# A change to a kernel

A Trainium2 kernel in raw Bass. Each change is traced through the code before it is run; then its result is given, and at the end why.

## The inputs

From the reference program:

~~~python
kernel_name = 'mk_conv_seq_d2_conv_nchw128_6e939a'
~~~

The reference program's inputs, by name, type and shape:

~~~text
x: float32 [4, 128, 64, 64]
L0_conv_ln1_w: float32 [128]
L0_conv_ln1_b: float32 [128]
L0_conv_qkv_w: float32 [384, 128]
L0_conv_proj_w: float32 [128, 128]
L0_conv_proj_b: float32 [128]
L0_conv_ln2_w: float32 [128]
L0_conv_ln2_b: float32 [128]
L0_conv_fc1_w: float32 [256, 128]
L0_conv_fc1_b: float32 [256]
L0_conv_fc2_w: float32 [128, 256]
L0_conv_fc2_b: float32 [128]
L1_conv_conv_w: float32 [128, 128, 3, 3]
L1_conv_conv_b: float32 [128]
L1_conv_gn_w: float32 [128]
L1_conv_gn_b: float32 [128]
L1_conv_in_proj_w: float32 [64, 16]
L1_conv_conv1d_w: float32 [32, 1, 4]
L1_conv_conv1d_b: float32 [32]
L1_conv_x_proj_w: float32 [33, 32]
L1_conv_dt_proj_w: float32 [32, 1]
L1_conv_dt_proj_b: float32 [32]
L1_conv_A_log: float32 [32, 16]
L1_conv_D: float32 [32]
L1_conv_out_proj_w: float32 [16, 32]
~~~

## The kernel

This version passes the check below. Parts that the changes do not touch are left out, as marked.

~~~python
from contextlib import ExitStack
import numpy as np
import concourse.bass as bass
from concourse import mybir
F32 = mybir.dt.float32
F16 = mybir.dt.float16
BF16 = mybir.dt.bfloat16
ALU = mybir.AluOpType
ACT = mybir.ActivationFunctionType
AX = mybir.AxisListType
C = 128
HEADS, HD = 4, 32
SIDE = 64
PAD = SIDE + 2
N = SIDE * SIDE
TC = 512
NCH = N // TC
ROWS = TC // SIDE
NJ = HEADS * NCH
# ... lines 20 to 22 left out
NB = 8
GROUPS_J = 6
# ... lines 25 to 35 left out
def consumed(J, u):
    last = (u + NB) // 3 + 1 if u < NB else GROUPS_J + (u - NB) // 3 + 1
    return J * GROUPS_J + last
START = 1
TWO = 2
L, F, E, ST_N, DCONV = 8, 16, 32, 16, 4
RB = 4
NM = N // TC
SLOTS = 11
# ... lines 45 to 53 stand in the diff
RAW = {"conv1d": 256, "dt_row": 128}
def build(nc, x_in, consts_in, raw_in, out, B):
    at, pos, raw_at, raw_pos = {}, 0, {}, 0
    for k, width in WIDTHS.items():
        at[k] = pos
# ... lines 59 to 62 left out
    with ExitStack() as ctx:
        sb = lambda name, shape, dt=F32: ctx.enter_context(nc.sbuf_tensor(name, shape, dt))
        sems = lambda names: [ctx.enter_context(nc.semaphore("s_" + name)) for name in names.split()]
# ... lines 66 to 73 left out
        def take(shape, dt=F32):
            size = int(np.prod(shape)) // (1 if dt == F32 else 2)
            assert used[0] + size <= ARENA, (used[0] + size, ARENA)
            a = arena[:, used[0]:used[0] + size]
            used[0] += size
            if dt != F32:
                a = a.bitcast(dt)
            if len(shape) == 2:
                a = a.rearrange("p (a b) -> p a b", a=shape[0])
            elif len(shape) == 3:
                a = a.rearrange("p (a b c) -> p a b c", a=shape[0], b=shape[1])
            return a
# ... lines 86 to 90 left out
        acc = take([2, 1024])
        osb, lns, rcp = take([TC]), take([TC]), take([TC])
        onrm = take([TC])[0:96, :]
        mx, cneg = take([TILES]), take([4])
        chi, clo = take([128], F16)[0:4, :], take([128], F16)[0:4, :]
        pcur = take([128])[0:96, :]
        used[0] = at_p
        xc, sq, rstd, z, xln = (take([2, TC]) for _ in range(5))
        lnv = take([TC])
        at_final = used[0]
        used[0] = 0
        xln2, hid = take([N]), take([4, TC])
        used[0] = 0
# ... lines 104 to 111 stand in the diff
        prod, cb = take([2, RB * ST_N]), take([2 * RB])
        gs, gsums = take([8]), take([NM])
        used[0] = 0
        raw = take([raw_pos])
        used[0] = at_final
        fin = take([N])
        xr = x
        ps = ctx.enter_context(nc.psum_tensor("ps", [128, 8, TC], F32))
        w = lambda k: cst[:, at[k]:at[k] + WIDTHS[k]]
        vec = lambda k: cst[:, at["vecs"] + VECS.index(k):at["vecs"] + VECS.index(k) + 1]
        s_cst, s_raw, s_x0, s_x, s_out = sems("cst raw x0 x out")
        s_prep, s_fill = sems("prep fill")
        s_mean, s_xc, s_sq, s_var, s_ln, s_rstd, s_z, s_xln = sems("mean xc sq var ln rstd z xln")
        s_qk, s_q1, s_q2, s_v, s_v1 = sems("qk q1 q2 v v1")
        s_sm, s_red, s_cneg, s_ct, s_chi, s_clo, s_cdma = sems("sm red cneg ct chi clo cdma")
        s_st, s_p32, s_pair, s_acc, s_pv, s_oev = sems("st p32 pair acc pv oev")
# ... lines 128 to 135 stand in the diff
        MEAN, VAR, QK, VB = 0, 1, 2, 6
        ST, SM, OB, TB = 0, 4, 6, 7
        FC1, FC2 = 2, 6
        YB, BB = 4, 5
        BANK = {"conv": 6, "turn": 7, "x0": 6, "x1": 7, "z0": 6, "z1": 7, "d0": 6, "d1": 7, "c": 6, "y0": 7,
                "u0": 6, "u1": 7, "y1": 6, "o": 7}
# ... lines 142 to 144 left out
        def front_read(M, what):
            return TWO + M * len(FRONT) + FRONT.index(what) + 1
        def back_read(M, what):
            return TWO + (M + 2) * len(BACK) + BACK.index(what) + 1
        def slot(t, par):
            return {1: 8, 4: 9, 5: 10}[t] if par and t in (1, 4, 5) else t
# ... lines 151 to 193 left out
        def heads(eng, body):
            body(0, 0, True, True, True)
            for h in range(HEADS):
                lo, hi = max(h * NCH, 1), min((h + 1) * NCH, NJ - 2)
# ... lines 198 to 202 left out
        def _(pe):
            def mean(i, L):
                pe.wait_ge(s_xc, START + L)
                nc.tensor.matmul(ps[:, MEAN, :], w("mean"), x[:, ds(i * TC, TC)],
                                 start=True, stop=True).then_inc(s_mean, 1)
            def var(par, L):
                pe.wait_ge(s_sq, L + 1)
                pe.wait_ge(s_ln, START + L)
                nc.tensor.matmul(ps[:, VAR, :], w("mean"), sq[:, par, :],
                                 start=True, stop=True).then_inc(s_var, 1)
            def project(par, K, which):
                for h in range(HEADS):
                    k = h + (HEADS if which == "wk" else 0)
                    pe.wait_ge(s_q2, K + k + 1)
                    nc.tensor.matmul(ps[0:96, QK + h, :], w(which)[:, 96 * h:96 * h + 96], xln[:, par, :],
                                     start=True, stop=True).then_inc(s_qk, 1)
            pe.wait_ge(s_cst, 16)
            pe.wait_ge(s_prep, 5)
            pe.sem_inc(s_pv, GROUPS_J)
            for q in (s_proj, s_fc2):
                pe.sem_inc(q, START)
            pe.sem_inc(s_sum, 3)
            pe.sem_inc(s_bw, len(BACK))
            pe.sem_inc(s_fc2, TWO - START)
            with pe.Fori(0, B) as b:
                pe.wait_ge(s_x0, (b + 1) * 16)
# ... lines 229 to 231 left out
                def qkv(i, par, more):
# ... lines 233 to 241 left out
                    pe.wait_ge(s_v1, START + b * NCH + i)
                    for t in range(4):
                        mm = nc.tensor.matmul(ps[:, VB, 128 * t:128 * t + 128], xln[:, par, 128 * t:128 * t + 128],
                                              w("wv"), start=True, stop=True)
                    mm.then_inc(s_v, 1)
# ... lines 247 to 252 left out
                def scores(j, u, head):
# ... lines 254 to 257 left out
                    for t in range(2):
                        mm = nc.tensor.matmul(ps[:, ST + 2 * (u % 2) + t, :],
# ... lines 260 to 262 left out
                def pv_round(j, h, r):
# ... lines 264 to 274 left out
                    mm = nc.tensor.matmul(ps[96:128, OB, :], w("ones"), acc[:, g % 2, TC * (r % 2):TC * (r % 2) + TC],
# ... lines 276 to 334 left out
                def fc1(i, par):
                    G = G0 + i
                    pe.wait_ge(s_xln, L2 + i + 1)
                    pe.wait_ge(s_gelu, 2 * G + START)
                    for n in range(2):
                        nc.tensor.matmul(ps[:, FC1 + 2 * par + n, :], w("w1")[:, 128 * n:128 * n + 128],
                                         xln2[:, ds(i * TC, TC)], start=True, stop=True).then_inc(s_fc1, 1)
                fc1(0, 0)
                def mlp(i, par, more):
# ... lines 344 to 346 left out
                    pe.wait_ge(s_gelu, 2 * G + 2 + START + 2)
                    pe.wait_ge(s_x2, START + G)
                    for n in range(2):
                        mm = nc.tensor.matmul(ps[:, FC2, :], w("w2")[:, 128 * n:128 * n + 128],
                                              hid[:, 2 * par + n, :], start=(n == 0), stop=(n == 1))
# ... lines 352 to 367 stand in the diff
                    pe.wait_ge(s_br, back_read(M - 3, "o"))
                    for r in range(RB):
                        mm = nc.tensor.transpose(ps[:, BANK["turn"], 128 * r:128 * r + 128],
                                                 yc[:, 128 * r:128 * r + 128], w("ident"))
                    mm.then_inc(s_fw, 1)
                def xi_half(S, n):
                    pe.wait_ge(s_fr, front_read(M0 + S, "turn"))
                    for t in range(4 * n, 4 * n + 4):
                        for r in range(RB):
                            mm = nc.tensor.matmul(ps[32 * r:32 * r + 32, BANK[f"x{n}"], 128 * (t % 4):128 * (t % 4) + 128],
                                                  w("xi")[:, 32 * t:32 * t + 32], yT[:, 128 * r:128 * r + 128],
                                                  start=True, stop=True)
                    mm.then_inc(s_fw, 1)
                def z_pair(S, n):
                    pe.wait_ge(s_fr, front_read(M0 + S, f"x{n}"))
                    for r in range(2):
                        rows = ps[:, BANK[f"z{n}"], :].rearrange("p (t r e) -> p t r e", t=L, r=2)[:, :, r, :]
                        mm = nc.tensor.matmul(rows, yT[:, 256 * n + 128 * r:256 * n + 128 * r + 128],
                                              w("z").rearrange("p (t e) -> p t e", t=L), start=True, stop=True)
                    mm.then_inc(s_fw, 1)
                def dt_half(S, par, n):
                    pe.wait_ge(s_fr, front_read(M0 + S, f"z{n}"))
                    nc.tensor.matmul(ps[:, BANK[f"d{n}"], :], w("dt"), xcT[:, par, TC * n:TC * n + TC],
                                     start=True, stop=True).then_inc(s_fw, 1)
                def bc_columns(S, par, bank, lo):
                    some = w("bc").rearrange("p (r k) -> p r k", r=RB)[:, :, lo:lo + ST_N]
                    for t in range(L):
                        mm = nc.tensor.matmul(ps[:, bank, 64 * t:64 * t + 64].rearrange("p (r n) -> p r n", r=RB),
                                              xcT[:, par, 128 * t:128 * t + 128], some, start=True, stop=True)
# ... lines 397 to 402 stand in the diff
                    bc_columns(S, par, BB, 0).then_inc(s_b, 1)
                def turn_u(S, n):
                    M = M0 + S
                    if n == 0:
                        pe.wait_ge(s_u, M + 1)
                        pe.wait_ge(s_fr, front_read(M, "c"))
                    else:
                        pe.wait_ge(s_br, back_read(M - 2, "y0"))
                    for t in range(4):
                        at = TC * n + 128 * t
                        mm = nc.tensor.transpose(ps[:, BANK[f"u{n}"], 128 * t:128 * t + 128], uT[:, at:at + 128], w("ident"))
                    mm.then_inc(s_fw, 1)
                def decay_rates(S, par, t):
                    M = M0 + S
                    if t == 1:
                        pe.wait_ge(s_dt, START + M + 1)
                        pe.wait_ge(s_mul, START + M * 14)
                    else:
                        pe.wait_ge(s_add, M * 12 + 2 * (t - 1))
                    for r in range(RB):
                        mm = nc.tensor.matmul(ps[:, r, :], dtT[32 * r:32 * r + 32, par, 128 * t:128 * t + 128],
                                              negA[32 * r:32 * r + 32, :, :].rearrange("p n e -> p (n e)"),
                                              start=True, stop=True)
                        if r % 2 == 1:
                            mm.then_inc(s_da, 1)
                def direct(S, par, half):
                    M = M0 + S
                    pe.wait_ge(s_gate, 3 + 2 * M + half)
                    if half == 0:
                        pe.wait_ge(s_ucb, START + M + 1)
                    for t in range(4):
                        nc.tensor.matmul(ps[:, YB, 128 * t:128 * t + 128],
                                         xcT[:, par, TC * half + 128 * t:TC * half + 128 * t + 128], w("D"),
                                         start=(t == 0), stop=False)
# ... lines 437 to 446 stand in the diff
                    for n in range(lo, hi):
                        for at, some in runs:
                            k = len(some)
                            of = H[:, at:at + k, :].rearrange("p s (q n e) -> p s q n e", q=RB, n=ST_N)[:, :, :, n, :]
# ... lines 451 to 470 stand in the diff
                        mm = nc.tensor.transpose(ps[:, BANK[f"y{n}"], 128 * t:128 * t + 128], ymc[:, at:at + 128], w("ident"))
                    mm.then_inc(s_bw, 1)
                def out_project(S, has_front):
                    M = M0 + S
                    pe.wait_ge(s_br, back_read(M, "y1"))
                    if has_front:
                        pe.wait_ge(s_fr, front_read(M + 2, "u1"))
                    rows = ps[:, BANK["o"], :].rearrange("p (r t f) -> p r t f", r=RB, t=L)
                    for t in range(L):
                        mm = nc.tensor.matmul(rows[:, :, t, :], ymT[:, 128 * t:128 * t + 128],
# ... lines 481 to 487 stand in the diff
                for n in range(2):
                    z_pair(0, n)
                for n in range(2):
                    dt_half(0, 0, n)
                c_columns(0, 0)
                b_columns(0, 0)
                for n in range(2):
                    turn_u(0, n)
                decay_rates(0, 0, 1)
                def scan_block(S, par, first, last):
# ... lines 498 to 556 stand in the diff
                nc.tensor.matmul(ps[:, GB, 0:NM], w("group"), gsums[:, :], start=True, stop=True).then_inc(s_gmm, 1)
                pe.wait_ge(s_gsq, b + 1)
                nc.tensor.matmul(ps[:, GB, 0:1], w("group"), gs[:, 2:3], start=True, stop=True).then_inc(s_gvv, 1)
        @block.scalar
        def _(act):
            def square(par, L):
                act.wait_ge(s_xc, START + L + 1)
                nc.scalar.activation(sq[:, par, :], xc[:, par, :], ACT.Square).then_inc(s_sq, 1)
            def inverse_deviation(par, L):
                act.wait_ge(s_var, L + 1)
                nc.scalar.activation(lnv[:, :], ps[:, VAR, :], ACT.Ln, bias=vec("eps")).then_inc(s_ln, 1)
                act.wait_ge(s_ln, START + L + 1)
                nc.scalar.activation(rstd[:, par, :], lnv[:, :], ACT.Exp, scale=-0.5).then_inc(s_rstd, 1)
            act.wait_ge(s_cst, 16)
            for q in (s_ln, s_oev, s_gelu, s_v1):
                act.sem_inc(q, START)
            act.sem_inc(s_gelu, 2)
            act.sem_inc(s_fr, TWO)
            act.sem_inc(s_br, TWO + 2 * len(BACK))
            nc.scalar.activation(expA[:, :], w("A"), ACT.Exp).then_inc(s_prep, 1)
            act.wait_ge(s_prep, 5)
            with act.Fori(0, B) as b:
                L0 = b * 2 * NCH
                nc.scalar.preload_act_table_set("natural_log_exp_and_others")
                square(0, L0)
                inverse_deviation(0, L0)
                def qkv(i, par, more):
                    L = L0 + i
# ... lines 585 to 634 left out
                def mlp(i, par, more):
                    G = b * NCH + i
                    act.wait_ge(s_fc2, START + G)
                    for n in range(2):
                        act.wait_ge(s_fc1, 2 * G + n + 1)
                        nc.scalar.activation(hid[:, 2 * par + n, :], ps[:, FC1 + 2 * par + n, :], ACT.Gelu,
                                             bias=vec(f"fc1_b{n}")).then_inc(s_gelu, 1)
                chunks(act, mlp)
                M0 = b * NM
                def front(S, what):
                    act.wait_ge(s_fw, (M0 + S) * len(FRONT) + FRONT.index(what) + 1)
                    return ps[:, BANK[what], :]
                def conv_rows(S):
                    act.wait_ge(s_dt, START + M0 + S)
                    nc.scalar.activation(yc[:, :], front(S, "conv"), ACT.Identity, bias=vec("conv_b")).then_inc(s_fr, 1)
                def turned_rows(S):
                    nc.scalar.activation(yT[:, :], front(S, "turn"), ACT.Copy).then_inc(s_fr, 1)
                def silus(S, par):
                    for n in range(2):
                        nc.scalar.activation(xcT[:, par, TC * n:TC * n + TC], front(S, f"x{n}"), ACT.Silu,
                                             bias=vec("conv1d_b")).then_inc(s_fr, 1)
                    if not (isinstance(S, int) and S < 4):
                        act.wait_ge(s_gate, 2 * (M0 + S) - 3)
                    for n in range(2):
                        to = gates_of(S).rearrange("p (t x) -> p t x", t=L)[:, :, 64 * n:64 * n + 64]
# ... lines 660 to 673 stand in the diff
                def c_rows(S, par):
                    act.wait_ge(s_hc, 14 * (M0 + S) + 1)
                    nc.scalar.activation(csb[:, par, :], front(S, "c"), ACT.Copy).then_inc(s_fr, 1)
                def u_rows(S, par):
                    for n in range(2):
                        nc.scalar.activation(us[:, par, TC * n:TC * n + TC], front(S, f"u{n}"), ACT.Copy).then_inc(s_fr, 1)
                def decays(S, t):
                    for pair in range(2):
                        act.wait_ge(s_da, (M0 + S) * 14 + 2 * (t - 1) + pair + 1)
                        nc.scalar.activation(decay(pair), decay(pair), ACT.Exp).then_inc(s_ex, 1)
                def back(S, what):
                    act.wait_ge(s_bw, len(BACK) + (M0 + S) * len(BACK) + BACK.index(what) + 1)
                    return ps[:, BANK[what], :]
                def gated_rows(S, n):
                    nc.scalar.activation(ymT[:, TC * n:TC * n + TC], back(S, f"y{n}"), ACT.Copy).then_inc(s_br, 1)
                def out_rows(S):
                    nc.scalar.activation(xr[:, ds(S * TC, TC)], back(S, "o"), ACT.Copy,
                                         accum_out=gsums[:, ds(S, 1)]).then_inc(s_br, 1)
# ... lines 692 to 698 stand in the diff
                decays(0, 1)
                def scan_block(S, par, first, last):
                    other = 1 - par
                    decays(S, 2)
                    if not last:
                        conv_rows(S + 1)
                    decays(S, 3)
                    if not last:
                        turned_rows(S + 1)
                    decays(S, 4)
                    if not last:
# ... lines 710 to 730 stand in the diff
                gated_rows(NM - 1, 1)
                out_rows(NM - 1)
                nc.scalar.preload_act_table_set("natural_log_exp_and_others")
                act.wait_ge(s_br, back_read(M0 + NM - 1, "o"))
                act.wait_ge(s_gmu, b + 1)
                nc.scalar.activation(fin[:, :], xr[:, :], ACT.Square, bias=gs[:, 1:2],
                                     accum_out=gs[:, 2:3]).then_inc(s_gsq, 1)
                act.wait_ge(s_gvv, b + 1)
                nc.scalar.activation(gs[:, 3:4], ps[:, GB, 0:1], ACT.Ln, bias=vec("eps")).then_inc(s_gln, 1)
# ... lines 740 to 742 left out
                for n in range(4):
                    nc.scalar.activation(fin[:, 1024 * n:1024 * n + 1024], xr[:, 1024 * n:1024 * n + 1024], ACT.Silu,
                                         scale=gs[:, 5:6], bias=gs[:, 6:7]).then_inc(s_gxp, 1)
        @block.vector
        def _(dve):
# ... lines 748 to 754 left out
            dve.sem_inc(s_q2, 4)
            dve.sem_inc(s_red, 2)
            dve.sem_inc(s_tbfree, 1)
            for q in (s_xc, s_on, s_x2, s_mul, s_dbx):
                dve.sem_inc(q, START)
            dve.sem_inc(s_gate, 3)
            dve.wait_ge(s_cst, 16)
            dve.wait_ge(s_raw, 16)
            r = lambda k: raw[:, raw_at[k]:raw_at[k] + RAW[k]]
            nc.vector.memset(x2[:, :, :], 0.0).then_inc(s_prep, 1)
            nc.vector.tensor_tensor(w("xi"), w("xi"), r("conv1d"), ALU.mult).then_inc(s_prep, 1)
            nc.vector.tensor_tensor(w("dt"), w("dt"), r("dt_row"), ALU.mult).then_inc(s_prep, 1)
            dve.wait_ge(s_prep, 4)
            nc.vector.tensor_tensor(negA[:, :, :], expA[:, :].unsqueeze(2).broadcast_to([128, ST_N, E]),
                                    w("mask").unsqueeze(1).broadcast_to([128, ST_N, E]), ALU.mult).then_inc(s_prep, 1)
            dve.wait_ge(s_prep, 5)
            with dve.Fori(0, B) as b:
                L0 = b * 2 * NCH
                centre(0, 0, L0)
                normalise(0, L0)
                def qkv(i, par, more):
                    L = L0 + i
                    K = (b * NCH + i) * 2 * HEADS
                    if more:
                        centre(i + 1, 1 - par, L + 1)
                    for k in range(2 * HEADS):
# ... lines 781 to 785 left out
                        low = st[r:r + 32, ds(i * TC + h * N, TC)]
# ... lines 787 to 866 left out
                M0 = b * NM
                def inputs(S, par, t):
# ... lines 869 to 875 left out
                    for pair in range(2):
                        nc.vector.tensor_tensor(rows_n_e(states(t, par, pair)), over_n(us[:, par, :], t, pair),
                                                over_e(ps[:, BB, :], t, pair), ALU.mult).then_inc(s_dbx, 1)
                def decayed(S, par, t):
                    M = M0 + S
                    for pair in range(2):
                        dve.wait_ge(s_ex, M * 14 + 2 * (t - 1) + pair + 1)
                        if t == 1:
                            dve.wait_ge(s_dbx, START + M * 14 + pair + 1)
                        else:
                            dve.wait_ge(s_add, M * 12 + 2 * (t - 2) + pair + 1)
                        if t == L - 1:
                            dve.wait_ge(s_sum, 3 * M + 3)
                        to = decay(pair) if t < L - 1 else states(t, par, pair)
                        nc.vector.tensor_tensor(to, decay(pair), states(t - 1, par, pair), ALU.mult).then_inc(s_mul, 1)
                def added(S, par, t):
                    M = M0 + S
                    for pair in range(2):
                        dve.wait_ge(s_mul, START + M * 14 + 2 * (t - 1) + pair + 1)
                        dve.wait_ge(s_dbx, START + M * 14 + 2 * t + pair + 1)
                        to = states(t, par, pair)
                        nc.vector.tensor_tensor(to, decay(pair), to, ALU.add).then_inc(s_add, 1)
                def dots(S, par):
                    M = M0 + S
                    dve.wait_ge(s_fr, front_read(M, "c"))
                    nc.vector.tensor_tensor(prod[:, :, :], ends(csb[:, par, :]), ends(ps[:, BB, :]), ALU.mult).then_inc(s_prod, 1)
                    dve.wait_ge(s_prod, M + 1)
# ... lines 903 to 914 stand in the diff
                def scan_block(S, par, first, last):
# ... lines 916 to 928 stand in the diff
                        inputs(S + 1, other, 1)
                        dots(S + 1, other)
                mblocks(dve, scan_block)
                gate(NM - 1, 1, 0)
                gate(NM - 1, 1, 1)
                dve.wait_ge(s_gmm, b + 1)
                nc.vector.tensor_reduce(gs[:, 1:2], ps[:, GB, 0:NM], AX.X, ALU.add, negate=True).then_inc(s_gmu, 1)
                dve.wait_ge(s_grs, b + 1)
                nc.vector.tensor_scalar(gs[:, 5:6], gs[:, 4:5], vec("gn_w"), None, ALU.mult).then_inc(s_gsc2, 1)
                dve.wait_ge(s_gsc2, b + 1)
                nc.vector.scalar_tensor_tensor(out=gs[:, 6:7], in0=gs[:, 1:2], scalar=gs[:, 5:6], in1=vec("gn_b"),
                                               op0=ALU.mult, op1=ALU.add).then_inc(s_gsc, 1)
                for n in range(4):
                    dve.wait_ge(s_gxp, b * 4 + n + 1)
                    rows = fin[:, 1024 * n:1024 * n + 1024].rearrange("p (r w) -> p r w", r=16)
                    nc.vector.tensor_tensor(rows, rows,
                                            x2[:, 16 * n + 1:16 * n + 17, 1:SIDE + 1], ALU.add).then_inc(s_fin, 1)
        @block.gpsimd
        def _(pool):
            def affine(par, L, norm):
                pool.wait_ge(s_z, L + 1)
                pool.sem_inc(s_seen, 1)
                nc.gpsimd.tensor_scalar(xln[:, par, :], z[:, par, :], vec(f"ln{norm}_w"), vec(f"ln{norm}_b"),
                                        ALU.mult, ALU.add).then_inc(s_xln, 1)
            pool.wait_ge(s_cst, 16)
            pool.sem_inc(s_dt, START)
            pool.sem_inc(s_ucb, START)
# ... lines 956 to 959 left out
            with pool.Fori(0, B) as b:
# ... lines 961 to 967 left out
                def weights(j, J):
                    pool.wait_ge(s_proj, START + J)
                    pool.sem_inc(s_seen, 1)
                    nc.gpsimd.tensor_copy(pcur[:, :], w("proj")[0:96, ds((j & (NJ - NCH)) * (128 // NCH), 128)]).then_inc(s_pcur, 1)
                def attend(j, first, has_next, has_max):
# ... lines 973 to 975 left out
                    for g in range(GROUPS_J - 1):
# ... lines 977 to 979 left out
                        pool.sem_inc(s_seen, 1)
                        nc.gpsimd.tensor_tensor(acc[:, g % 2, :], p32[:, u % NB, :], p32[:, (u + 1) % NB, :],
                                                ALU.add).then_inc(s_pair, 1)
                        pool.wait_ge(s_p32, J * UNITS + u + 3)
                        pool.wait_ge(s_pair, J * (GROUPS_J - 1) + g + 1)
                        nc.gpsimd.tensor_tensor(acc[:, g % 2, :], acc[:, g % 2, :], p32[:, (u + 2) % NB, :],
                                                ALU.add).then_inc(s_acc, 1)
                    pool.wait_ge(s_p32, (J + 1) * UNITS)
                    pool.wait_ge(s_pv, J * GROUPS_J + GROUPS_J + 4)
                    pool.sem_inc(s_seen, 1)
                    nc.gpsimd.tensor_tensor(acc[:, 1, 0:TC], p32[:, (UNITS - 1) % NB, 0:TC],
                                            p32[:, (UNITS - 1) % NB, TC:2 * TC], ALU.add).then_inc(s_acc, 1)
# ... lines 992 to 1010 stand in the diff
                    pool.wait_ge(s_cb, M0 + S + 1)
                    pool.wait_ge(s_fr, front_read(M0 + S, "u1"))
                    nc.gpsimd.tensor_tensor(ucb[:, par, :].rearrange("p (t r e) -> p t r e", t=2, r=RB),
                                            ends(us[:, par, :]).rearrange("p t (r e) -> p t r e", r=RB),
                                            cb[:, :].rearrange("p (t r) -> p t r", t=2).unsqueeze(3).broadcast_to([128, 2, RB, E]),
                                            ALU.mult).then_inc(s_ucb, 1)
                def times_c(S, par, t, pair):
# ... lines 1018 to 1034 stand in the diff
                ones_of_k()
        @block.sync
        def _(sp):
            sp.dma_start(cst[:, :], consts_in).then_inc(s_cst, 16)
            sp.dma_start(raw[:, :], raw_in).then_inc(s_raw, 16)
            sp.sem_inc(s_out, START)
# ... lines 1041 to 1047 left out
            def send_rows(j, J):
                sp.wait_ge(s_clo, J + 1)
                sp.sem_inc(s_step, 1)
# ... lines 1051 to 1071 left out
def layout(inp):
# ... lines 1073 to 1089 left out
    vec = {k: L0(k) for k in ("ln1_w", "ln1_b", "ln2_w", "ln2_b", "fc2_b")}
    vec["fc1_b0"], vec["fc1_b1"] = L0("fc1_b")[:128], L0("fc1_b")[128:]
    vec["eps"] = np.full(128, EPS, np.float32)
    M = lambda k: g["L1_conv_" + k]
# ... lines 1094 to 1104 left out
    dt_col, dt_row, bc, o_w = (np.zeros((4, E, 4, n), np.float32) for n in (E, E, 2 * ST_N, F))
# ... lines 1106 to 1110 left out
    parts["dt"], parts["bc"], parts["out"] = dt_col.reshape(128, 128), bc.reshape(128, 128), o_w.reshape(128, 64)
    row = np.arange(128)
    parts["D"] = np.diag(np.tile(M("D"), 4))
    n_group = C // GROUPS * N
    parts["group"] = np.where(row[:, None] // 32 == row // 32, np.float32(1.0 / n_group), np.float32(0))
# ... lines 1116 to 1122 stand in the diff
    return join(parts, WIDTHS), join(raws, RAW)
def kernel(**inputs):
    import concourse.bacc as bacc
    from concourse.bass_utils import run_bass_kernel_spmd
    nc = bacc.Bacc("TRN2", target_bir_lowering=False, num_devices=1)
    x = np.ascontiguousarray(inputs["x"])
# ... lines 1129 to 1136 left out
~~~

## The check

Each version is built for the chip and then run in the instruction-level simulator with its race detector on. The run must end, and the outputs must be finite and agree with the reference within bounds. A version can fail by a data race, a semaphore race, a deadlock, NaN or inf, wrong values, a read of memory that it has not written, or a refusal by the build. The simulator fills memory that was never written with NaN and refuses most reads of bytes that still belong to an earlier tile.

## Change 1, to the kernel above

~~~diff
--- before.py
+++ after.py
@@ -45,9 +45,10 @@
 FRONT = ("conv", "turn", "x0", "x1", "z0", "z1", "d0", "d1", "c", "u0", "u1")
 BACK = ("y0", "y1", "o")
 STEPS = range(1, L)
+FOLDED = ST_N // 2
 GROUPS = 4
 VECS = ["ln1_w", "ln1_b", "ln2_w", "ln2_b", "fc1_b0", "fc1_b1", "fc2_b", "eps",
-        "conv_b", "gn_w", "gn_b", "conv1d_b", "dt_b"]
+        "conv_b", "gn_w", "gn_b", "conv1d_b", "dt_b", "dt_over"]
 WIDTHS = {"mean": 128, "ident": 128, "ones": 32, "wq": 384, "wk": 384, "wv": 128, "proj": 512, "spread": 128, "head_bias": 4,
           "w1": 256, "w2": 256, "vecs": len(VECS), "conv": 9 * 128, "xi": 256, "z": 256, "dt": 128, "bc": 128,
           "out": 64, "D": 128, "group": 128, "A": ST_N, "mask": E}
@@ -104,8 +105,8 @@
         H = take([SLOTS, RB * ST_N * E])
         xcT, us, dtT = (take([2, L * 128]) for _ in range(3))
         sz = take([4, L * 128])
-        vdt, mdt = take([L * 128]), take([L * 128])
-        uT, yc, yT = vdt, mdt[:, 0:TC], mdt[:, TC:2 * TC]
+        over, mdt = take([L * 128]), take([L * 128])
+        uT, yc, yT = over, mdt[:, 0:TC], mdt[:, TC:2 * TC]
         csb = take([2, L * RB * ST_N])
         ucb = take([2, 2 * 128])
         ymc, ymT = take([L * 128]), take([L * 128])
@@ -128,8 +129,8 @@
         s_lns, s_rcp, s_bc, s_on, s_pcur, s_proj, s_tbfree = sems("lns rcp bc on pcur proj tbfree")
         s_fc1, s_gelu, s_fc2, s_x2 = sems("fc1 gelu fc2 x2")
         s_fw, s_fr, s_bw, s_br = sems("fw fr bw br")
-        s_m, s_over, s_e, s_l, s_dt, s_u, s_b = sems("m over e l dt u b")
-        s_da, s_ex, s_mul, s_add, s_dbx, s_hc, s_sum = sems("da ex mul add dbx hc sum")
+        s_m, s_e, s_l, s_dt, s_u, s_b = sems("m e l dt u b")
+        s_da, s_ex, s_mul, s_add, s_dbx, s_hc, s_fold, s_sum = sems("da ex mul add dbx hc fold sum")
         s_prod, s_cb, s_ucb, s_gate = sems("prod cb ucb gate")
         s_gmm, s_gmu, s_gsq, s_gvv, s_gln, s_grs, s_gsc2, s_gsc, s_gxp, s_fin = sems("gmm gmu gsq gvv gln grs gsc2 gsc gxp fin")
         s_seen, s_step = sems("seen step")
@@ -352,16 +353,18 @@
                     mm.then_inc(s_fc2, 1)
                 chunks(pe, mlp)
                 M0 = b * NM
-                def conv(S):
-                    M = M0 + S
-                    pe.wait_ge(s_fr, M * len(FRONT) + 1)
-                    pe.wait_ge(s_br, back_read(M - 3, "y1"))
-                    for n in range(9):
+                def conv(S, lo, hi):
+                    M = M0 + S
+                    if lo == 0:
+                        pe.wait_ge(s_fr, M * len(FRONT) + 1)
+                        pe.wait_ge(s_br, back_read(M - 3, "y1"))
+                    for n in range(lo, hi):
                         rows = x2[:, ds(8 * S + n // 3, 8), n % 3:n % 3 + SIDE]
                         mm = nc.tensor.matmul(ps[:, BANK["conv"], :].rearrange("p (r w) -> p r w", r=8),
                                               w("conv")[:, 128 * n:128 * n + 128], rows,
                                               start=(n == 0), stop=(n == 8))
-                    mm.then_inc(s_fw, 1)
+                    if hi == 9:
+                        mm.then_inc(s_fw, 1)
                 def turn(S):
                     M = M0 + S
                     pe.wait_ge(s_fr, front_read(M, "conv"))
@@ -397,6 +400,7 @@
                     return mm
                 def c_columns(S, par):
                     pe.wait_ge(s_fr, front_read(M0 + S, "d0"))
+                    pe.wait_ge(s_m, 2 * (M0 + S) + 1)
                     bc_columns(S, par, BANK["c"], ST_N).then_inc(s_fw, 1)
                 def b_columns(S, par):
                     pe.wait_ge(s_dbx, START + (M0 + S) * 14)
@@ -437,10 +441,10 @@
                     at = 384 if half else 0
                     nc.tensor.matmul(ps[:, YB, at:at + 128], w("ident"), ucb[:, par, 128 * half:128 * half + 128],
                                      start=False, stop=False)
-                def sum_states(S, ts, ranks, par, lo, hi):
+                def sum_states(S, ts, par, lo, hi):
                     M = M0 + S
                     if lo == 0:
-                        pe.wait_ge(s_hc, 15 + 14 * M + (14 if 7 in ts else 6))
+                        pe.wait_ge(s_fold, 7 * M + (7 if 7 in ts else 3))
                     runs = [(slot(ts[0], par), ts)]
                     if len(ts) == 4 and par:
                         runs = [(slot(4, par), ts[:2]), (slot(6, par), ts[2:])]
@@ -451,20 +455,22 @@
                             to = ps[:, YB, 128 * (some[0] % 4):128 * (some[0] % 4) + 128 * k]
                             mm = nc.tensor.matmul(to.rearrange("p (s q e) -> p s q e", s=k, q=RB), w("ident"), of,
                                                   start=False,
-                                                  stop=(n == ST_N - 1 and ts != (2, 3) and some is runs[-1][1]))
-                    if hi == ST_N:
+                                                  stop=(n == FOLDED - 1 and ts != (2, 3) and some is runs[-1][1]))
+                    if hi == FOLDED:
                         mm.then_inc(s_sum, 1)
                 def sum_23(S, par, lo, hi):
-                    sum_states(S, (2, 3), None, par, lo, hi)
+                    sum_states(S, (2, 3), par, lo, hi)
                 def sum_1(S, par):
-                    sum_states(S, (1,), None, par, 0, ST_N)
+                    sum_states(S, (1,), par, 0, FOLDED)
                 def sum_4567(S, par, lo, hi):
-                    sum_states(S, (4, 5, 6, 7), None, par, lo, hi)
+                    sum_states(S, (4, 5, 6, 7), par, lo, hi)
                 def turn_y(S, n, has_front):
                     M = M0 + S
                     pe.wait_ge(s_gate, 3 + 2 * M + n + 1)
                     if has_front:
                         pe.wait_ge(s_fr, front_read(M + 2, "u0" if n else "d1"))
+                        if n == 0:
+                            pe.wait_ge(s_m, 2 * (M + 2) + 2)
                     pe.wait_ge(s_br, back_read(M - 1, "o"))
                     for t in range(4):
                         at = TC * n + 128 * t
@@ -481,7 +487,7 @@
                                               w("out").rearrange("p (r f) -> p r f", r=RB), start=True, stop=True)
                     mm.then_inc(s_bw, 1)
                 pe.wait_ge(s_x2, START + (b + 1) * NCH)
-                conv(0)
+                conv(0, 0, 9)
                 turn(0)
                 for n in range(2):
                     xi_half(0, n)
@@ -498,59 +504,52 @@
                     other = 1 - par
                     decay_rates(S, par, 2)
                     if not last:
-                        conv(S + 1)
+                        conv(S + 1, 0, 6)
                     decay_rates(S, par, 3)
+                    if not last:
+                        conv(S + 1, 6, 9)
                     if not first:
                         direct(S - 1, other, 1)
                     if not last:
                         turn(S + 1)
+                    decay_rates(S, par, 4)
                     if not first:
-                        sum_4567(S - 1, other, 0, 6)
-                    decay_rates(S, par, 4)
-                    if not last:
-                        xi_half(S + 1, 0)
-                        xi_half(S + 1, 1)
+                        sum_4567(S - 1, other, 0, 2)
+                    if not last:
+                        for n in range(2):
+                            xi_half(S + 1, n)
+                        for n in range(2):
+                            z_pair(S + 1, n)
+                    decay_rates(S, par, 5)
+                    if not last:
+                        for n in range(2):
+                            dt_half(S + 1, other, n)
                     if not first:
-                        sum_4567(S - 1, other, 6, 8)
-                    if not last:
-                        z_pair(S + 1, 0)
-                        z_pair(S + 1, 1)
-                    if not first:
-                        sum_4567(S - 1, other, 8, 10)
-                    decay_rates(S, par, 5)
-                    if not first:
-                        sum_4567(S - 1, other, 10, 12)
-                    if not last:
-                        dt_half(S + 1, other, 0)
-                        dt_half(S + 1, other, 1)
-                    if not first:
-                        sum_4567(S - 1, other, 12, 16)
+                        sum_4567(S - 1, other, 2, FOLDED)
                     decay_rates(S, par, 6)
                     if not last:
                         c_columns(S + 1, other)
                     if not first:
                         turn_y(S - 1, 0, not last)
+                    decay_rates(S, par, 7)
+                    if not last:
+                        for n in range(2):
+                            turn_u(S + 1, n)
+                        b_columns(S + 1, other)
                     direct(S, par, 0)
-                    sum_23(S, par, 0, 8)
-                    decay_rates(S, par, 7)
-                    sum_23(S, par, 8, 10)
-                    if not last:
-                        turn_u(S + 1, 0)
-                        turn_u(S + 1, 1)
-                        b_columns(S + 1, other)
+                    sum_23(S, par, 0, 4)
+                    if not last:
+                        decay_rates(S + 1, other, 1)
                     if not first:
                         turn_y(S - 1, 1, not last)
-                    sum_23(S, par, 10, 13)
-                    if not last:
-                        decay_rates(S + 1, other, 1)
+                    sum_23(S, par, 4, FOLDED)
+                    sum_1(S, par)
                     if not first:
                         out_project(S - 1, not last)
-                    sum_23(S, par, 13, 16)
-                    sum_1(S, par)
                 mblocks(pe, scan_block)
                 direct(NM - 1, 1, 1)
                 turn_y(NM - 1, 0, False)
-                sum_4567(NM - 1, 1, 0, ST_N)
+                sum_4567(NM - 1, 1, 0, FOLDED)
                 turn_y(NM - 1, 1, False)
                 out_project(NM - 1, False)
                 pe.wait_ge(s_br, back_read(M0 + NM - 1, "o"))
@@ -660,14 +659,13 @@
                         nc.scalar.activation(to, front(S, f"z{n}").rearrange("p (t x) -> p t x", t=L),
                                              ACT.Silu).then_inc(s_fr, 1)
                     nc.scalar.preload_act_table_set("natural_log_exp_and_others")
-                def raw_dt(S):
-                    act.wait_ge(s_dt, START + M0 + S)
+                def dt_over(S):
                     for n in range(2):
-                        nc.scalar.activation(vdt[:, TC * n:TC * n + TC], front(S, f"d{n}"), ACT.Identity,
-                                             bias=vec("dt_b")).then_inc(s_fr, 1)
+                        nc.scalar.activation(over[:, TC * n:TC * n + TC], front(S, f"d{n}"), ACT.Relu,
+                                             bias=vec("dt_over")).then_inc(s_fr, 1)
                 def soft_dt(S):
                     M = M0 + S
-                    act.wait_ge(s_m, M + 1)
+                    act.wait_ge(s_m, 2 * M + 2)
                     nc.scalar.activation(mdt[:, :], mdt[:, :], ACT.Exp).then_inc(s_e, 1)
                     act.wait_ge(s_e, M + 1)
                     nc.scalar.activation(mdt[:, :], mdt[:, :], ACT.Ln, bias=1.0).then_inc(s_l, 1)
@@ -692,7 +690,7 @@
                 conv_rows(0)
                 turned_rows(0)
                 silus(0, 0)
-                raw_dt(0)
+                dt_over(0)
                 soft_dt(0)
                 c_rows(0, 0)
                 u_rows(0, 0)
@@ -710,21 +708,20 @@
                         silus(S + 1, other)
                     decays(S, 5)
                     if not last:
-                        raw_dt(S + 1)
+                        dt_over(S + 1)
+                        soft_dt(S + 1)
                     decays(S, 6)
                     if not last:
-                        soft_dt(S + 1)
                         c_rows(S + 1, other)
                     if not first:
                         gated_rows(S - 1, 0)
                     decays(S, 7)
                     if not last:
                         u_rows(S + 1, other)
+                    if not last:
+                        decays(S + 1, 1)
                     if not first:
                         gated_rows(S - 1, 1)
-                    if not last:
-                        decays(S + 1, 1)
-                    if not first:
                         out_rows(S - 1)
                 mblocks(act, scan_block)
                 gated_rows(NM - 1, 0)
@@ -903,12 +900,18 @@
                     dve.wait_ge(s_ucb, START + M)
                     nc.vector.tensor_reduce(cb[:, :], prod[:, :, :].rearrange("p t (r n) -> p (t r) n", n=ST_N), AX.X,
                                             ALU.add).then_inc(s_cb, 1)
+                def bounded_dt(S):
+                    for n in range(2):
+                        dve.wait_ge(s_fw, (M0 + S) * len(FRONT) + FRONT.index(f"d{n}") + 1)
+                        nc.vector.tensor_scalar(mdt[:, TC * n:TC * n + TC], ps[:, BANK[f"d{n}"], :], vec("dt_b"), 30.0,
+                                                ALU.add, ALU.min).then_inc(s_m, 1)
                 def gate(S, par, n):
                     M = M0 + S
                     dve.wait_ge(s_sum, 3 * M + 5 + n)
                     dve.wait_ge(s_bw, len(BACK) * M + n + 1)
                     nc.vector.tensor_tensor(ymc[:, TC * n:TC * n + TC], ps[:, YB, :], gates_of(S)[:, TC * n:TC * n + TC],
                                             ALU.mult).then_inc(s_gate, 1)
+                bounded_dt(0)
                 inputs(0, 0, 0)
                 inputs(0, 0, 1)
                 dots(0, 0)
@@ -916,13 +919,15 @@
                     other = 1 - par
                     for t in STEPS:
                         decayed(S, par, t)
+                        if t == 5 and not last:
+                            bounded_dt(S + 1)
                         if t < L - 1:
                             added(S, par, t)
                         if t < L - 2:
                             inputs(S, par, t + 1)
                         if t == 1 and not first:
                             gate(S - 1, other, 0)
-                        if t == 4 and not first:
+                        if t == 5 and not first:
                             gate(S - 1, other, 1)
                     if not last:
                         inputs(S + 1, other, 0)
@@ -992,19 +997,11 @@
                 qchunks(pool, attend)
                 weights(NJ - 1, b * NJ + NJ - 1)
                 M0 = b * NM
-                def soft_dt(S):
-                    M = M0 + S
+                def dt_u(S, par):
+                    M = M0 + S
+                    pool.wait_ge(s_l, M + 1)
                     pool.wait_ge(s_fr, front_read(M, "d1"))
-                    pool.sem_inc(s_seen, 1)
-                    nc.gpsimd.tensor_scalar(mdt[:, :], vdt[:, :], 30.0, None, ALU.min).then_inc(s_m, 1)
-                    pool.wait_ge(s_m, M + 1)
-                    pool.sem_inc(s_seen, 1)
-                    nc.gpsimd.tensor_scalar(vdt[:, :], vdt[:, :], -30.0, 0.0, ALU.add, ALU.max).then_inc(s_over, 1)
-                def dt_u(S, par):
-                    M = M0 + S
-                    pool.wait_ge(s_over, M + 1)
-                    pool.wait_ge(s_l, M + 1)
-                    nc.gpsimd.tensor_tensor(dtT[:, par, :], vdt[:, :], mdt[:, :], ALU.add).then_inc(s_dt, 1)
+                    nc.gpsimd.tensor_tensor(dtT[:, par, :], over[:, :], mdt[:, :], ALU.add).then_inc(s_dt, 1)
                     pool.wait_ge(s_dt, START + M + 1)
                     nc.gpsimd.tensor_tensor(uT[:, :], dtT[:, par, :], xcT[:, par, :], ALU.mult).then_inc(s_u, 1)
                 def direct(S, par):
@@ -1018,17 +1015,19 @@
                     pool.wait_ge(s_mul, START + (M0 + S) * 14 + 2 * min(t, L - 2) + pair + 1)
                     of = rows_n_e(states(t, par, pair))
                     nc.gpsimd.tensor_tensor(of, of, over_e(csb[:, par, :], t, pair), ALU.mult).then_inc(s_hc, 1)
-                soft_dt(0)
+                def fold(S, par, t):
+                    pool.wait_ge(s_hc, 15 + (M0 + S) * 14 + 2 * t)
+                    half = H[:, slot(t, par), :].rearrange("p (q k x) -> p q k x", q=RB, k=2)
+                    nc.gpsimd.tensor_tensor(half[:, :, 0, :], half[:, :, 0, :], half[:, :, 1, :], ALU.add).then_inc(s_fold, 1)
                 dt_u(0, 0)
                 def scan_block(S, par, first, last):
                     direct(S, par)
                     for t in STEPS:
-                        if t == 4 and not last:
-                            soft_dt(S + 1)
                         times_c(S, par, t, 0)
+                        times_c(S, par, t, 1)
                         if t == 4 and not last:
                             dt_u(S + 1, 1 - par)
-                        times_c(S, par, t, 1)
+                        fold(S, par, t)
                 mblocks(pool, scan_block)
                 pool.wait_ge(s_sum, 3 + (M0 + NM) * 3)
                 pool.sem_inc(s_seen, 1)
@@ -1116,7 +1115,7 @@
     parts["A"] = np.tile(M("A_log"), (4, 1))
     parts["mask"] = np.where(row[:, None] % E == np.arange(E), np.float32(-1), np.float32(0))
     vec.update(conv_b=M("conv_b"), gn_w=M("gn_w"), gn_b=M("gn_b"), conv1d_b=np.tile(M("conv1d_b"), 4),
-               dt_b=np.tile(M("dt_proj_b"), 4))
+               dt_b=np.tile(M("dt_proj_b"), 4), dt_over=np.tile(M("dt_proj_b"), 4) - np.float32(30))
     parts["vecs"] = np.stack([vec[k] for k in VECS], 1)
     raws = {"conv1d": taps.reshape(128, 256), "dt_row": dt_row.reshape(128, 128)}
     join = lambda d, keys: np.ascontiguousarray(np.concatenate([np.asarray(d[k], np.float32) for k in keys], 1))
~~~

### Trace

1. The hunks, in the diff's order.
- Constants: `FOLDED` = 8; `dt_over` added to `VECS`, so `cst` grows one fp32 column.
- `vdt` becomes `over`, same size; `uT` aliases it; `yc` and `yT` still alias `mdt`.
- `s_over` goes, `s_fold` comes.
- PE: `conv` is split; `c_columns` and `turn_y` get `s_m` waits; `sum_states` waits on `s_fold` and runs 8 ranks; the block schedule is reordered.
- ACT: `raw_dt` becomes a Relu `dt_over`; `soft_dt` waits `2 * M + 2` and moves before `decays(S, 6)`; `decays(S + 1, 1)` precedes `gated_rows(S - 1, 1)` (as before).
- DVE: new `bounded_dt` reads banks 6 and 7 and writes `mdt`; gate 1 moves from t=4 to t=5.
- Pool: its `soft_dt` goes; `dt_u` loses a wait; `fold` is added.
- Layout: the `dt_over` vector.

2. Arithmetic of dt. `mdt` = min(d + dt_b, 30), then Exp, then Ln with bias 1. `over` = max(d + dt_b - 30, 0). The sum is the former softplus split. `parts["vecs"]` stacks by `VECS`, and `vec.update` supplies `dt_over` before it. The DVE operation takes one PSUM tensor, an SBUF [P,1] scalar and an immediate; its output is SBUF. Relu sits in every table set, so the loaded ln/exp set holds it, as the Trainium skill's ScalarE page says. This closes.

3. Counts of `s_m`. DVE adds 2 per block with no start value. For M=0, `soft_dt` waits 2, `c_columns` waits 1. For M=5 they wait 12 and 11, after 10 from earlier blocks. In `turn_y(S - 1, 0)`, M+2 is M0+S+1, so the wait is for both halves of block S+1, just produced. The last block has `has_front` False. Closed.

4. `mdt` bytes. Could DVE overwrite `yc` or `yT` while PE reads them? `bounded_dt` waits for `s_fw` at d0. PE issued turn, both `xi_half` and both `z_pair` before d0, and matmuls complete in program order, so those reads are over. ACT's writes of `yc` and `yT` were waited on by PE through `s_fr`. The prior block's Pool read of `mdt` is covered by `act.wait_ge(s_dt, START + M0 + S)` in `conv_rows`. Exp waits for both DVE halves and Pool waits on `s_l`. Closed.

5. `over` and `uT`. ACT writes `over` for S+1 after its own `u_rows(S)`, which waited for `s_fw` u1, so PE has finished reading `uT`. Pool wrote `uT` before PE's `s_u` wait. Pool's read of `over` follows `front_read(.., "d1")`, both Relus done. The removed `s_over` wait guarded Pool's own second step, now absent. Closed.

6. Banks 6 and 7 reused by PE after two readers. Bank 6: d0 then c; `c_columns` waits for ACT through `s_fr` and DVE through `s_m` 2M+1. Bank 7: d1 then y0, which waits for `d1` and for `s_m` at both halves. When `first` holds there is no y0 and u1 comes next. `turn_u` n=0 waits `s_u`, which follows `s_l`, which follows `s_m` 2M+2 and both Relus. Closed.

7. Can ACT and DVE read banks 6 and 7 together? ACT reads `front(S, f"d{n}")` after `s_fw`; DVE reads `ps[:, BANK[f"d{n}"], :]` after the same count. Nothing orders one after the other. The Trainium skill's PSUM page says that two engines on one bank and quadrant collide, reads against reads included. So on silicon this pair is hazardous. In terms of bytes both are reads, and neither changes the other's data. Whether the simulator's detector applies the bank rule to two reads cannot be settled from the printed lines. This stays open as the one live risk.

8. `fold`. `s_hc` starts at 15: the old sum waited `15 + 14 * M + 14` for a whole block of 14. For M=0, t=1 fold waits 17, after two increments of `times_c`; t=7 waits 29. For M=7, t=7 waits 127 = 15+98+14. Both pairs are therefore complete, and a wait separates the Pool instructions. The view `(q k x)` has q=4, k=2, x=256, so rank n gains rank n+8. `sum_states` reads ranks 0 to 7 with the unchanged `n=ST_N` stride. The scan's last reader of state t is `decayed(t+1)`, already awaited through `s_mul`. Closed.

9. `s_fold` is 7 per block. `sum_23` and `sum_1` wait 7M+3, the folds of t=1,2,3; `sum_4567` waits 7M+7. For par=1, runs start at slots 9 and 6, matching `slot`. The slot reuse waits inside `inputs` are left out; the visible `s_sum` order remains 23, 1, 4567, and each sum now follows its fold. The stop flag moves to rank 7, the last issued.

10. Split conv. `conv(S + 1, 0, 6)` opens bank 6, `decay_rates(S, par, 3)` writes banks 0 to 3, and ranks 6 to 8 resume without start. Bank 6 has no other user between. `s_fw` rises once, at hi == 9, so the FRONT order conv, turn, x, z, d, c, u holds.

11. Does the new DVE wait at t=5 close a cycle? In a middle block PE's `decay_rates(5)` waits for added 4, already issued. ACT has done `silus(S + 1)` before `decays(5)`. `dt_half` waits only for z0 and z1. So `bounded_dt` is released, then added 5 releases `decay_rates(6)`. PE runs `sum_4567` before that; its fold wait concerns block S-1, whose muls are finished. `inputs(S, par, 6)` and gate 1 follow `added` of t=5, and neither is needed by `dt_half`. No cycle.

12. Pool at t=4 waits for `s_l`, which comes from ACT after DVE t=5. DVE reaches t=5 without Pool's t=4 work of this block in any visible wait. PE's `turn_u` comes after `decay_rates(7)`, which does not wait for Pool. ACT's `u_rows` comes after `decays(7)`. Then `direct(S, par, 0)` needs gates through M-1, and gate 1 at t=5 supplies them. `turn_y(S - 1, 1)` needs u0 read, which ACT does before `decays(S + 1, 1)`. Closed.

13. Gates and `YB`. `direct(S - 1, other, 1)` waits for gate 0 of S-1, at DVE t=1. Gate 1 waits `3 * M + 6`, reached by `sum_4567` before `decay_rates(6)`. `silus` writes `xcT[other]` only after x0, and PE issued `direct(S - 1, other, 1)` before that, so its read is over.

14. Prologue and tail. PE's `c_columns(0, 0)` waits for `bounded_dt(0)`, first in DVE's Mamba section; ACT runs `dt_over(0)`, `soft_dt(0)`, then Pool `dt_u(0, 0)`. The tail has no front waits, and `sum_4567(NM - 1, 1, 0, FOLDED)` waits for fold 7.

15. Weighing. Counts, aliases and ordering all close. The riskiest new access is the DVE read of the d banks beside ACT's read; against PE's rewrite it is closed by `pe.wait_ge(s_m, 2 * (M0 + S) + 1)` and the `turn_y` wait. Against ACT's read only the bank rule objects. The forecast is a pass, with a bank conflict as the main alternative.

Verdict before the run: it passes the check (chance of passing: 64 in 100).

### Result

The version failed with a data race.

~~~text
PsumBankConflict: PSUM bank conflict (core 0): Activation READ(ps) and the earlier DVE READ(ps) both use PSUM bank 6, partitions 0-31, and nothing orders them: the earlier instruction is DVE instruction #1301 and engine Activation is only synchronized with DVE instructions through #1300.
Prior Instruction I-7724 : DVE TensorScalarPtr wait:S[s_fw]>=R[DVE_tmp_7721] out=[dt.float32@arena_set+33792:[[38656, 128], [1, 512]]] in=[dt.float32@ps_set+3072:[[4096, 128], [1, 512]], dt.float32@cst_set+2352:[[4642, 128], [1, 1]], 30] op0=AluOpType.add reverse0=False op1=AluOpType.min reverse1=False apply_transpose=False is_tensor_scalar_addr=False is_scalar_tensor_tensor=False is_tensor_tensor_scan=False negate_second_output=False  update:S[s_m]++1
Current Instruction I-5974 : ACT Activation wait:S[s_fw]>=R[Activation_tmp_5971] out=[dt.float32@arena_set+32768:[[38656, 128], [1, 512]]] in=[dt.float32@ps_set+3072:[[4096, 128], [1, 512]], dt.float32@cst_set+2353:[[4642, 128], [1, 1]], 1, 0] func=ActivationFunctionType.Relu  update:S[s_fr]++1
~~~

## Trying a fix

Step 7 found it: both engines wait only on `s_fw`. DVE I-7724 in `bounded_dt` and ACT I-5974 in `dt_over` read bank 6 for d0, unordered. Bank 7 and d1 repeat the slip, so each Relu must wait for its half's `s_m` count.

~~~diff
--- before.py
+++ after.py
@@ -662,4 +662,5 @@
                 def dt_over(S):
                     for n in range(2):
+                        act.wait_ge(s_m, 2 * (M0 + S) + n + 1)
                         nc.scalar.activation(over[:, TC * n:TC * n + TC], front(S, f"d{n}"), ACT.Relu,
                                              bias=vec("dt_over")).then_inc(s_fr, 1)
~~~

`s_m` reaches `2 * (M0 + S) + n + 1` when DVE finishes half n, so each Relu follows the DVE read of its bank. `soft_dt` already waited for both halves directly afterwards, and `bounded_dt` needs neither Relu, so no cycle appears. A pass is likely; a second conflict or deadlock in the new schedule, or a wait in the left-out part of `inputs`, remains the risk. Chance of passing: 85 in 100.

The patched version passed the check.

The pass confirms that the missing order between the two readers was the fault; with both halves ordered, no other fault stood behind it in this check; the patched version was not run on a chip. The added wait cures the fault. It gives up the overlap of each Relu with the DVE read of the same half, which the bank rule forbids. It also leaves the two PE waits on `s_m` and the one in `soft_dt` redundant by the code.

## Why change 1 failed

The rule is the Trainium skill's, on its PSUM page: two engines on one bank and quadrant must be ordered, reads against reads included. Before the change ACT alone read the d banks, in `raw_dt`, and Pool worked on the SBUF copy `vdt`. The results on a chip are at risk if the reads overlap, which no wait in the changed code prevents: for streams made to overlap, the page reports `PSUM_COLLISION` on 20/20 executes, and mostly wrong data for colliding readers. On a chip. This kernel is not run.

The trace in hindsight. Step 7 found the exact pair, then left it open because the detector's treatment of two reads "cannot be settled from the printed lines". Its remark that "neither changes the other's data" applied the byte rule where the bank rule governs. The check's list of outcomes names data races but not bank conflicts. The PSUM page that the step cited does include reads against reads, which made the pair a fault on the chip and a failure the better forecast.

Step 15 then forecast a pass with an unordered pair in hand, and wrote "Counts, aliases and ordering all close" although step 7 had not closed. Step 1 also has a false remark: it says that `decays(S + 1, 1)` precedes `gated_rows(S - 1, 1)` "(as before)", but in the old code `gated_rows(S - 1, 1)` came first. That reordering is not the fault reported.

Step 6 is right about PE against the two readers, but it orders only the writer. The arithmetic of step 8 holds on recount, such as 15+98+14=127 for the last fold of M=7. The start of 15 for `s_hc` is inferred there, since its initial increment is left out.

To carry over. When a change gives a second engine a read of a PSUM bank and quadrant that another engine already reads, look for a wait, or a chain of waits, that orders one reader after the other. Separate waits on the producer, and the producer's waits on both before rewriting, do not order them.
